# A change to a kernel

A Trainium2 kernel in Tile. Each change is traced through the code before it is run; then its result is given, and at the end why.

## The inputs

From the reference program:

~~~python
kernel_name = 'mk_prb_d2_jaxref_r8_4bf721'
~~~

The reference program's inputs, by name, type and shape:

~~~text
L0_attn_x: float32 [2, 1024, 512]
L0_attn_Wqkv: float32 [512, 384]
L0_attn_bqkv: float32 [384]
L0_attn_Wo: float32 [128, 512]
L0_attn_bo: float32 [512]
L0_ffn_W_res: float32 [16, 512]
L0_ffn_W_pre: float32 [4, 512]
L0_ffn_W_post: float32 [4, 512]
L0_ffn_H_res_base: float32 [4, 4]
L0_ffn_H_pre_base: float32 [4]
L0_ffn_H_post_base: float32 [4]
L0_ffn_gate: float32 [1]
L0_ffn_W_branch: float32 [128, 128]
L1_attn_Wq: float32 [4096, 512]
L1_attn_Wk_down: float32 [256, 512]
L1_attn_Wv_down: float32 [256, 512]
L1_attn_Wk_up: float32 [1024, 256]
L1_attn_Wv_up: float32 [1024, 256]
L1_attn_Wo: float32 [512, 4096]
L1_ffn_weight: float32 [512, 512]
L1_ffn_lora_A: float32 [8, 512, 16]
L1_ffn_lora_B: float32 [8, 16, 512]
L1_ffn_gw1: float32 [32, 512]
L1_ffn_gb1: float32 [32]
L1_ffn_ln_gamma: float32 [32]
L1_ffn_ln_beta: float32 [32]
L1_ffn_gw2: float32 [8, 32]
L1_ffn_gb2: float32 [8]
~~~

## The kernel

This version passes the check below.

~~~python
import math
from contextlib import ExitStack
import concourse.bass as bass
import concourse.tile as tile
from concourse import mybir
from concourse._compat import with_exitstack
F16 = mybir.dt.float16
F32 = mybir.dt.float32
AF = mybir.ActivationFunctionType
ALU = mybir.AluOpType
AX = mybir.AxisListType
PSUM = bass.MemoryType.PSUM
P = 128
S = 1024
NB = 2
NT = S // P
H = 512
NC = H // P
NH = 32
NG = 8
NEG = -1.0e30
CAPACITY = 768.0
LN_EPS = 1e-5
RMS_EPS = 1.1920929e-07
FB, HB, PB, LB = 6, 4, 3, 3
POOL_ROWS = ()
LP = (0, 1)
SK0, SKN, MX0, PH = 0, 128, 18, 16
PSCALE = 16384.0
@with_exitstack
def tile_model(ctx: ExitStack, tc: tile.TileContext, out: bass.AP, a: dict):
    nc = tc.nc
    V, A, G = nc.vector, nc.scalar, nc.gpsimd
    const = ctx.enter_context(tc.tile_pool(name="const", bufs=1))
    sb = ctx.enter_context(tc.tile_pool(name="sb", bufs=2))
    ps = ctx.enter_context(tc.tile_pool(name="ps", bufs=2, space=PSUM))
    count = [0]
    def T(tag, shape, dt=F32, bufs=None):
        count[0] += 1
        kw = {} if bufs is None else {"bufs": bufs}
        return sb.tile(shape, dt, tag=tag, name=f"{tag}_{count[0]}", **kw)
    def C(name, shape, dt=F32):
        return const.tile(shape, dt, tag=name, name=name)
    def PP(shape=(P, 512)):
        count[0] += 1
        return ps.tile(list(shape), F32, tag="pp", name=f"pp_{count[0]}", bufs=3)
    def bc(ap, axis, n):
        return ap.unsqueeze(axis).to_broadcast(
            [*ap.shape[:axis], n, *ap.shape[axis:]])
    PASSES = ((0, 0), (0, 1), (1, 0))
    def mm3(dst, pairs):
        n = len(pairs)
        for i, (lhs, rhs) in enumerate(pairs):
            for j, (l, r) in enumerate(PASSES):
                nc.tensor.matmul(dst, lhs(l), rhs(r),
                                 start=(i == 0 and j == 0),
                                 stop=(i == n - 1 and j == 2))
    def split_pool(stage, hl_hi, hl_lo, scale):
        G.tensor_scalar(stage, stage, scale, 1.0, ALU.mult, ALU.mult)
        G.tensor_scalar(hl_hi, stage, 1.0, 1.0, ALU.mult, ALU.mult)
        G.tensor_tensor(hl_lo, stage, hl_hi, ALU.subtract)
    def split_dve(src, hl_hi, hl_lo, scale):
        V.tensor_scalar(hl_hi, src, scale, None, ALU.mult)
        V.scalar_tensor_tensor(hl_lo, src, scale, hl_hi, ALU.mult, ALU.subtract)
    def evac(src, hl_hi, hl_lo, scale):
        A.activation(hl_hi, src, AF.Copy, scale=scale)
        return V.scalar_tensor_tensor(hl_lo, src, scale, hl_hi, ALU.mult, ALU.subtract)
    A.preload_act_table_set("natural_log_exp_and_others")
    mask = C("mask", [P, 512])
    G.memset(mask, 0.0)
    G.affine_select(mask[:, 384:512], mask[:, 384:512], [[-1, P]],
                    ALU.is_ge, NEG, base=0, channel_multiplier=1)
    ones = C("ones", [P, P], F16)
    G.memset(ones, 1.0)
    pm = C("pm", [P, 8])
    for e in range(8):
        G.memset(pm[:, e:e + 1], 8.0 - e)
    def bcast_rows(name, src, n):
        t = C(name, [P, n])
        nc.sync.dma_start(t, src.partition_broadcast(P))
        return t
    acc = {}
    def load_x(b):
        for t in range(NT):
            acc[b, t] = C(f"acc{b}_{t}", [P, H])
            nc.sync.dma_start(acc[b, t], a["x"][(b * NT + t) * P:(b * NT + t + 1) * P, :])
    load_x(0)
    w0 = T("cmp", [P, NC * 2 * S], F16, bufs=1)
    cut = [0]
    def part0(*shape):
        n = math.prod(shape)
        v = w0[:, cut[0]:cut[0] + n]
        cut[0] += n
        return v
    wqk0 = part0(NC, 2, 256).rearrange("p (c l n) -> p c l n", c=NC, l=2)
    wv0 = part0(NC, 2, 152).rearrange("p (c l n) -> p c l n", c=NC, l=2)
    wb0 = part0(2, P).rearrange("p (l n) -> p l n", l=2)
    wo0 = part0(2, H).rearrange("p (l n) -> p l n", l=2)
    st_v = T("P", [P, NC, 152], bufs=PB)
    nc.sync.dma_start(st_v[:, :, 0:128], a["Wqkv"][:, 256:384].rearrange("(c p) n -> p c n", p=P))
    nc.sync.dma_start(st_v[:, :, 128:152], a["Wcat"].rearrange("(c p) n -> p c n", p=P))
    base24 = bcast_rows("base24", a["base"], 24)
    st_qk = T("P", [P, NC, 256], bufs=PB)
    nc.sync.dma_start(st_qk, a["Wqkv"][:, 0:256].rearrange("(c p) n -> p c n", p=P))
    bqkv = C("bqkv", [P, 3])
    nc.sync.dma_start(bqkv, a["bqkv"].rearrange("(t p) -> p t", p=P))
    st_o = T("P", [P, 5 * P], bufs=PB)
    nc.sync.dma_start(st_o[:, 0:P], a["Wbranch"])
    nc.sync.dma_start(st_o[:, P:], a["Wo0"])
    bo_st = T("f2k", [1, H], bufs=FB)
    nc.sync.dma_start(bo_st, a["bo"].unsqueeze(0))
    gate = bcast_rows("gate", a["gate"], 1)
    load_x(1)
    gb1 = bcast_rows("gb1", a["gb1"], 32)
    gam = bcast_rows("gam", a["ln_gamma"], 32)
    bet = bcast_rows("bet", a["ln_beta"], 32)
    gb2 = bcast_rows("gb2", a["gb2"], 8)
    gw2 = bcast_rows("gw2", a["gw2"], 256)
    bo = C("bo", [1, 2, H], F16)
    row = C("row", [1, P], F16)
    G.memset(row, 32.0)
    gs = C("gs", [P, 2])
    def split_w0a():
        evac(st_v[:, :, 128:152], wv0[:, :, 0, 128:152], wv0[:, :, 1, 128:152], 256.0)
        evac(st_v[:, :, 0:128], wv0[:, :, 0, 0:128], wv0[:, :, 1, 0:128], 8.0)
    def split_w0b():
        evac(st_qk, wqk0[:, :, 0, :], wqk0[:, :, 1, :], 8.0)
        A.activation(bqkv, bqkv, AF.Copy, scale=32.0)
        split_pool(st_o[:, 0:P], wb0[:, 0], wb0[:, 1], 32.0)
        split_pool(st_o[:, P:], wo0[:, 0], wo0[:, 1], 32.0)
        split_pool(bo_st, bo[:, 0], bo[:, 1], 32.0)
        A.activation(gs[:, 1:2], gate, AF.Exp, scale=-1.0)
        V.tensor_scalar(gs[:, 0:1], gs[:, 1:2], 1.0, 4.0, ALU.add, ALU.mult)
        V.reciprocal(gs[:, 0:1], gs[:, 0:1])
        V.tensor_tensor(gs[:, 1:2], gs[:, 1:2], gs[:, 0:1], ALU.mult)
    last_pool, last_row = [None], [None]
    def rsqrt(y, ve, tag):
        t = T(tag, list(ve.shape), bufs=2)
        A.activation(t, ve, AF.Ln)
        A.activation(y, t, AF.Exp, scale=-0.5)
        V.tensor_tensor(t, y, y, ALU.mult)
        V.tensor_tensor(t, t, ve, ALU.mult)
        V.tensor_scalar(t, t, -0.5, 1.5, ALU.mult, ALU.add)
        V.tensor_tensor(y, y, t, ALU.mult)
    def layernorm(b, tag):
        mv = C(f"mv{tag}{b}", [P, NT, 2])
        rs = C(f"rs{tag}{b}", [P, 3, NT])
        return mv, rs
    def layernorm_tiles(b, mv, rs, ts):
        ve = T("ve", [P, NT], bufs=2)
        sl = slice(ts[0], ts[-1] + 1)
        for t in ts:
            st = T("bnst", [P, 6], bufs=2)
            V.bn_stats(st, acc[b, t])
            V.bn_aggr(mv[:, t, :], st)
        V.tensor_scalar(ve[:, sl], mv[:, sl, 1], LN_EPS, None, ALU.add)
        rsqrt(rs[:, 0, sl], ve[:, sl], "rs")
        V.tensor_scalar(rs[:, 2, sl], rs[:, 0, sl], 4.0, None, ALU.mult)
        V.scalar_tensor_tensor(rs[:, 1, sl], mv[:, sl, 0], -1.0, rs[:, 2, sl],
                               ALU.mult, ALU.mult)
    def normed_T(b, mv, rs, t, dst, pool):
        xn = T("f2k", [P, NC, P], bufs=FB)
        xf = xn.rearrange("p c d -> p (c d)")
        hl = T("h2k", [P, NC, 2, P], F16, bufs=HB)
        if pool:
            G.tensor_scalar(xf, acc[b, t], rs[:, 2, t:t + 1], rs[:, 1, t:t + 1], ALU.mult, ALU.add)
        else:
            V.tensor_scalar(xf, acc[b, t], rs[:, 2, t:t + 1], rs[:, 1, t:t + 1], ALU.mult, ALU.add)
        A.activation(hl[:, :, 0, :], xn, AF.Copy)
        eng = G if pool else V
        lo = eng.tensor_tensor(hl[:, :, 1, :], xn, hl[:, :, 0, :], ALU.subtract)
        if pool:
            last_pool[0] = lo
        nc.sync.dma_start_transpose(dst, hl.rearrange("p c l d -> p (c l d)"))
    def proj_T(w, xT, half):
        p = PP()
        sl = slice(4 * half, 4 * half + 4)
        mm3(p, [(lambda l, c=c: w(c, l), lambda r, c=c: xT[:, sl, 2 * c + r, :])
                for c in range(NC)])
        return p
    def rows_scores(Q, K, i, causal):
        W = P * (i + 1) if causal else S
        pieces = [(0, W)] if W <= 512 else [(0, W // 2), (W // 2, W // 2)]
        got = []
        for o, w in pieces:
            count[0] += 1
            pt = ps.tile([P, 512], F32, tag="s", name=f"s_{count[0]}", bufs=3)
            mm3(pt[:, :w], [(lambda l: Q[:, l, i * P:(i + 1) * P],
                             lambda r: K[:, r, o:o + w])])
            got.append((o, w, pt))
        return got
    def rows_exp(pieces, causal, scale):
        W = pieces[-1][0] + pieces[-1][1]
        Pm = T("P", [P, S], bufs=PB)
        nm = T("nm", [P, 2], bufs=4)
        last = None
        for k, (o, w, pt) in enumerate(pieces):
            first = 1.0e30 if last is None else last
            if causal and o + w == W:
                last_row[0] = V.tensor_tensor_reduce(Pm[:, o:o + w], pt[:, :w], mask[:, 512 - w:],
                                       -scale, first, ALU.add, ALU.min,
                                       nm[:, k:k + 1])
            else:
                last_row[0] = V.tensor_scalar(Pm[:, o:o + w], pt[:, :w], -scale, first,
                                ALU.mult, ALU.min, accum_out=nm[:, k:k + 1])
            last = nm[:, k:k + 1]
        r = T("r", [P, 2], bufs=4)
        A.activation(Pm[:, :W], Pm[:, :W], AF.Exp, bias=last, scale=-1.0,
                     accum_out=r[:, 0:1])
        return Pm, r, W
    def rows_hi(Pm, r, W, pool):
        V.reciprocal(r[:, 1:2], r[:, 0:1])
        V.tensor_scalar(r[:, 1:2], r[:, 1:2], PSCALE, None, ALU.mult)
        hl = T("Phl", [P, NT, 2, P], F16, bufs=LB)
        p3 = Pm[:, :W].rearrange("p (j k) -> p j k", k=P)
        if pool:
            A.activation(Pm[:, :W], Pm[:, :W], AF.Copy, scale=r[:, 1:2])
            A.activation(hl[:, :W // P, 0, :], p3, AF.Copy)
        else:
            A.activation(hl[:, :W // P, 0, :], p3, AF.Copy, scale=r[:, 1:2])
        return hl
    def rows_lo(Pm, r, W, pool, hl, dst):
        n = W // P
        p3 = Pm[:, :W].rearrange("p (j k) -> p j k", k=P)
        if pool:
            G.tensor_tensor(hl[:, :n, 1, :], p3, hl[:, :n, 0, :], ALU.subtract)
        else:
            V.scalar_tensor_tensor(hl[:, :n, 1, :], p3, r[:, 1:2], hl[:, :n, 0, :],
                                   ALU.mult, ALU.subtract)
        nc.sync.dma_start_transpose(dst[:, 0:2 * n, :],
                                    hl[:, :n].rearrange("p j l k -> p (j l k)"))
    pending = []
    def row_step(Q, K, i, causal, scale, dst, pool):
        if Q is not None:
            pieces = rows_scores(Q, K, i, causal)
        if pending:
            *what, d = pending.pop()
            old = (*what, rows_hi(*what), d)
        else:
            old = None
        if Q is not None:
            pending.append((*rows_exp(pieces, causal, scale), pool, dst()))
        if old:
            rows_lo(*old)
    def attn_out(Vh, PT, half, causal):
        count[0] += 1
        p = ps.tile([P, 4, P], F32, tag="av", name=f"av_{count[0]}", bufs=2)
        nj = 4 * half + 4 if causal else NT
        for j in range(nj):
            q0 = max(0, j - 4 * half) if causal else 0
            for k, (l, r) in enumerate(PASSES):
                nc.tensor.matmul(p[:, q0:, :], Vh(j, l), PT[:, q0:, 2 * j + r, :],
                                 start=(j == 0 and k == 0),
                                 stop=(j == nj - 1 and k == 2))
        return p
    SC0 = 1.0 / (math.sqrt(128.0) * 1024.0)
    logit, Hm = {}, {}
    def front0(b):
        mv, rs = layernorm(b, "a")
        xT = T("xT", [P, NT, 2 * NC, P], F16, bufs=1)
        layernorm_tiles(b, mv, rs, range(NT))
        if b == 0:
            split_w0a()
        for t in range(NT):
            normed_T(b, mv, rs, t, xT[:, t], b == 1 or t % 2 == 1)
        ms = T("rms", [P, NT], bufs=2)
        V.tensor_tensor(ms, rs[:, 0], rs[:, 0], ALU.mult)
        V.tensor_tensor(ms, ms, mv[:, :, 1], ALU.mult)
        V.tensor_scalar(ms, ms, RMS_EPS, None, ALU.add)
        rf = T("rf", [P, NT], bufs=2)
        rsqrt(rf, ms, "rs")
        V.tensor_scalar(rf, rf, 1.0 / 1024.0, None, ALU.mult)
        lg = C(f"lg{b}", [P, NT, 24])
        Vh = T("V", [P, NT, 2, P], F16, bufs=2)
        for t in range(NT):
            p = PP()
            mm3(p[:, :152], [(lambda l, c=c: xT[:, t, 2 * c + l, :],
                              lambda r, c=c: wv0[:, c, r, :]) for c in range(NC)])
            evac(p[:, 0:128], Vh[:, t, 0, :], Vh[:, t, 1, :], 1.0)
            V.scalar_tensor_tensor(lg[:, t, :], p[:, 128:152], rf[:, t:t + 1], base24,
                                   ALU.mult, ALU.add)
        logit[b] = lg
        hh = C(f"hh{b}", [P, NT, 2, 4])
        l4 = lg[:, :, 16:24].rearrange("p t (k n) -> p t k n", k=2)
        h4 = hh
        mx = T("hmx", [P, NT, 2], bufs=1)
        V.tensor_reduce(mx, l4, AX.X, ALU.max)
        V.tensor_tensor(h4, l4, bc(mx, 3, 4), ALU.subtract)
        A.activation(h4, h4, AF.Exp)
        V.tensor_reduce(mx, h4, AX.X, ALU.add)
        V.reciprocal(mx, mx)
        V.tensor_tensor(h4, h4, bc(mx, 3, 4), ALU.mult)
        V.tensor_scalar(hh[:, :, 1, :], hh[:, :, 1, :], 1.0 / 128.0, None, ALU.mult)
        if b == 0:
            split_w0b()
        Q = T("Q", [P, 2, S], F16, bufs=2)
        K = T("K", [P, 2, S], F16, bufs=2)
        for half in range(2):
            sl = slice(512 * half, 512 * half + 512)
            for k, dst in ((0, Q), (1, K)):
                p = proj_T(lambda c, l: wqk0[:, c, l, k * P:(k + 1) * P], xT, half)
                A.activation(dst[:, 0, sl], p, AF.Identity, bias=bqkv[:, k:k + 1])
                V.scalar_tensor_tensor(dst[:, 1, sl], p, bqkv[:, k:k + 1],
                                       dst[:, 0, sl], ALU.add, ALU.subtract)
        return Q, K, Vh, xT, hh, rs
    def branch0(b, xT, hh):
        y4s = []
        for t in range(NT):
            p = PP((P, 4, P))
            for n in range(4):
                mm3(p[:, n], [(lambda l: xT[:, t, 2 * n + l, :], lambda r: wb0[:, r, :])])
            y4 = T("AO", [P, 4, P], bufs=8)
            for n in range(4):
                A.activation(y4[:, n], p[:, n], AF.Copy, scale=hh[:, t, 0, n:n + 1])
            y4s.append(y4)
        return y4s
    def branch0_add(b, t, y4, hh):
        G.tensor_tensor(y4[:, 0:2], y4[:, 0:2], y4[:, 2:4], ALU.add)
        y = T("y", [P, P], bufs=2)
        G.tensor_tensor(y, y4[:, 0], y4[:, 1], ALU.add)
        G.tensor_tensor(y4, bc(y, 1, 4), bc(hh[:, t, 1, :], 2, P), ALU.mult)
        af = acc[b, t]
        G.tensor_tensor(af, af, y4.rearrange("p i c -> p (i c)"), ALU.add)
    def attn0(b, Q, K, Vh):
        for half in range(2):
            PT = T("PTb", [P, 4, 2 * NT, P], F16, bufs=1)
            for i in range(4 * half, 4 * half + 4):
                row_step(Q, K, i, False, SC0, lambda: PT[:, i % 4], i % 2 in LP)
            row_step(None, None, None, None, None, None, None)
            p = attn_out(lambda j, l: Vh[:, j, l, :], PT, half, False)
            p = p.rearrange("p a b -> p (a b)")
            ao = T("f2k", [P, 512], bufs=FB)
            bv = bqkv[:, 2:3]
            V.tensor_scalar(ao, p, 1.0 / PSCALE, bv, ALU.mult, ALU.add)
            hl = T("wo", [P, 2, 512], F16, bufs=4)
            split_dve(ao, hl[:, 0], hl[:, 1], 1.0)
            for q in range(4):
                t = 4 * half + q
                p = PP()
                for r in range(2):
                    nc.tensor.matmul(p, row, bo[:, r], start=(r == 0), stop=False)
                for k, (l, r) in enumerate(PASSES):
                    nc.tensor.matmul(p, hl[:, l, q * P:(q + 1) * P], wo0[:, r, :],
                                     start=False, stop=(k == 2))
                V.scalar_tensor_tensor(acc[b, t], p, 1.0 / 1024.0, acc[b, t],
                                       ALU.mult, ALU.add)
    def sinkhorn(b, lg):
        Z = T("Z", [P, NT, 4, 4], bufs=1)
        Kt = T("Kt", [P, NT, 4, 4], bufs=1)
        M = T("M", [P, NT, 4, 4], bufs=1)
        aa = T("aa", [P, NT, 4], bufs=1)
        bb = T("bb", [P, NT, 4], bufs=1)
        f2 = lambda x: x.rearrange("p t i j -> p (t i) j")
        f1 = lambda x: x.rearrange("p t i -> p (t i)")
        cols = lambda x: x.rearrange("p t i j -> p t j i")
        def over_i(x):
            return bc(x, 2, 4)
        def over_j(x):
            return bc(f1(x), 2, 4)
        V.tensor_scalar(Z.rearrange("p t i j -> p t (i j)"), lg[:, :, 0:16], 10.0, None, ALU.mult)
        yield
        V.tensor_reduce(aa, Z, AX.X, ALU.max)
        V.tensor_tensor(f2(Z), f2(Z), over_j(aa), ALU.subtract)
        A.activation(M, Z, AF.Exp)
        V.tensor_reduce(aa, M, AX.X, ALU.add)
        A.activation(aa, aa, AF.Ln)
        V.tensor_tensor(f2(Z), f2(Z), over_j(aa), ALU.subtract)
        V.tensor_reduce(bb, cols(Z), AX.X, ALU.max)
        V.tensor_tensor(Z, Z, over_i(bb), ALU.subtract)
        A.activation(M, Z, AF.Exp)
        V.tensor_reduce(bb, cols(M), AX.X, ALU.add)
        A.activation(bb, bb, AF.Ln)
        V.tensor_tensor(Z, Z, over_i(bb), ALU.subtract)
        A.activation(Kt, Z, AF.Exp)
        yield
        fresh = True
        for it in range(1, 50):
            if fresh:
                V.tensor_reduce(aa, Kt, AX.X, ALU.add)
            else:
                V.tensor_tensor(M, Kt, over_i(bb), ALU.mult)
                V.tensor_reduce(aa, M, AX.X, ALU.add)
            fresh = False
            V.reciprocal(aa, aa)
            V.tensor_tensor(f2(M), f2(Kt), over_j(aa), ALU.mult)
            V.tensor_reduce(bb, cols(M), AX.X, ALU.add)
            V.reciprocal(bb, bb)
            if it == 25:
                A.activation(aa, aa, AF.Ln)
                A.activation(bb, bb, AF.Ln)
                V.tensor_tensor(f2(Z), f2(Z), over_j(aa), ALU.add)
                V.tensor_tensor(Z, Z, over_i(bb), ALU.add)
                A.activation(Kt, Z, AF.Exp)
                fresh = True
            yield
        V.tensor_tensor(M, M, over_i(bb), ALU.mult)
        Hm[b] = C(f"Hm{b}", [P, NT, 4, 4])
        V.tensor_scalar(Hm[b], M, gs[:, 0:1], None, ALU.mult)
        for n in range(4):
            V.tensor_scalar(Hm[b][:, :, n, n], Hm[b][:, :, n, n], gs[:, 1:2], None, ALU.add)
    def mix0(b, t, rs, pool):
        xr = T("f2k", [P, H], bufs=FB)
        nc.sync.dma_start(xr, a["x"][(b * NT + t) * P:(b * NT + t + 1) * P, :])
        G.tensor_scalar(xr, xr, rs[:, 2, t:t + 1], rs[:, 1, t:t + 1], ALU.mult, ALU.add)
        for j in range(NC):
            xj = xr[:, j * P:(j + 1) * P]
            if pool:
                m = T("f2k", [P, H], bufs=FB)
                for i in range(NC):
                    A.activation(m[:, i * P:(i + 1) * P], xj, AF.Copy, scale=Hm[b][:, t, i, j:j + 1])
                G.tensor_tensor(acc[b, t], acc[b, t], m, ALU.add)
                continue
            for i in range(NC):
                d = acc[b, t][:, i * P:(i + 1) * P]
                V.scalar_tensor_tensor(d, xj, Hm[b][:, t, i, j:j + 1], d, ALU.mult, ALU.add)
    SC1 = 1.0 / (math.sqrt(128.0) * 128.0)
    xT1, cmp, last_lat = {}, {}, [None]
    def lat_weights():
        wl = T("PTa", [P, 4, 2, NC, P], F16, bufs=1)
        for mc in range(4):
            st = T("f2k", [P, NC, P], bufs=FB)
            nc.gpsimd.dma_start(st, a["Wlat"][mc])
            split_pool(st, wl[:, mc, 0], wl[:, mc, 1], 32.0)
        return wl
    def lat_block(b, wl, th):
        p = proj_T(lambda c, l: wl[:, l, c, :], xT1[b], th)
        return p
    def lat_evac(b, mc, th, p):
        cm = cmp[b]
        for hh in range(2):
            h = 2 * mc + hh
            for par in range(2):
                src = p[hh * 64:hh * 64 + 64, :].rearrange("p (m a e) -> p e a m", a=4, e=2)[:, par]
                dst = cm[par * 64:par * 64 + 64, :, :, h * P + 64 * th:h * P + 64 * th + 64]
                last_lat[0] = evac(src, dst[:, :, 0, :], dst[:, :, 1, :], 0.125)
    def latents(b, wl=None):
        cmp[b] = T("cmp", [P, NC, 2, S], F16, bufs=1)
        if wl is not None:
            for th in range(2):
                for mc in range(4):
                    lat_evac(b, mc, th, lat_block(b, wl[:, mc], th))
            return
        for mc in range(4):
            st = T("f2k", [P, NC, P], bufs=FB)
            nc.gpsimd.dma_start(st, a["Wlat"][mc])
            w1 = T("wq", [P, 2, NC, P], F16, bufs=2)
            split_pool(st, w1[:, 0], w1[:, 1], 32.0)
            for th in range(2):
                lat_evac(b, mc, th, lat_block(b, w1, th))
    def load_w(tag, src, scale, bufs):
        st = T("f2k", [P, 512], bufs=FB)
        nc.gpsimd.dma_start(st, src)
        hl = T(tag, [P, 2, 512], F16, bufs=bufs)
        split_pool(st, hl[:, 0], hl[:, 1], scale)
        return hl
    def kv(b, g):
        w = load_w("h2k", a["Wup"][g], 32.0, HB).rearrange("p l (s c d) -> p l s c d", s=2, c=2)
        cm = cmp[b]
        K = T("K", [P, 2, S], F16, bufs=2)
        for half in range(2):
            sl = slice(512 * half, 512 * half + 512)
            p = PP()
            mm3(p, [(lambda l, c=c: w[:, l, 0, c, :],
                     lambda r, c=c: cm[:, c, r, sl]) for c in range(2)])
            evac(p, K[:, 0, sl], K[:, 1, sl], 1.0 / 64.0)
        Vh = T("V", [P, 2, NT, P], F16, bufs=2)
        for half in range(2):
            p = PP((P, 4, P))
            for q in range(4):
                t = 4 * half + q
                mm3(p[:, q], [(lambda l, c=c: cm[:, 2 + c, l, t * P:(t + 1) * P],
                               lambda r, c=c: w[:, r, 1, c, :]) for c in range(2)])
            sl = slice(4 * half, 4 * half + 4)
            evac(p, Vh[:, 0, sl], Vh[:, 1, sl], 1.0 / 64.0)
        return K, Vh
    def qproj_w(b, h):
        return load_w("wq", a["Wq"][h], 32.0, 2).rearrange("p l (c d) -> p l c d", c=NC)
    def qproj(b, w, Q, half):
        p = proj_T(lambda c, l: w[:, l, c, :], xT1[b], half)
        sl = slice(512 * half, 512 * half + 512)
        evac(p, Q[:, 0, sl], Q[:, 1, sl], 0.125)
    def wo_block(b, t, AOs, wos, last):
        p = PP()
        q0 = (t % 4) * P
        mm3(p, [(lambda l, q=q: AOs[q][:, l, q0:q0 + P],
                 lambda r, q=q: wos[q][:, r, :]) for q in range(4)])
        V.scalar_tensor_tensor(acc[b, t], p, 1.0 / 256.0, acc[b, t], ALU.mult, ALU.add)
        if last:
            nc.scalar.dma_start(out[(b * NT + t) * P:(b * NT + t + 1) * P, :], acc[b, t])
    def head_av(Vh, PT, half):
        p = attn_out(lambda j, l: Vh[:, l, j, :], PT, half, True)
        ao = T("AO", [P, 2, 512], F16, bufs=8)
        evac(p.rearrange("p a b -> p (a b)"), ao[:, 0], ao[:, 1], 1.0 / PSCALE)
        return ao
    def layer1_attn(extra):
        N = NB * NH
        fill = {}
        def at(h, s, f):
            h, s = h + s // NT, s % NT
            fill.setdefault((h, s), []).append(f)
        kvs, Qs, PTs, AOs, wos, qw = {}, {}, {}, {}, {}, {}
        def load_q(h):
            qw[h] = qproj_w(h // NH, h % NH)
        def q_half(h, half):
            if half == 0:
                Qs[h] = T("Q", [P, 2, S], F16, bufs=2)
            qproj(h // NH, qw[h], Qs[h], half)
        def av(h, half):
            AOs[h, half] = head_av(kvs[h // 4][1], PTs[h, half], half)
        def load_wo(h):
            n = h % NH
            wos[h] = load_w("wo", a["WoT"][n * P:(n + 1) * P, :], 32.0, 4)
        def wo(g, t):
            hs = range(4 * g, 4 * g + 4)
            wo_block(g // NG, t, [AOs[h, t // 4] for h in hs], [wos[h] for h in hs],
                     g % NG == NG - 1)
        def kv_next(g):
            kvs[g] = kv(g // NG, g % NG)
        kv_next(0)
        load_q(0)
        q_half(0, 0)
        q_half(0, 1)
        load_q(1)
        for h in range(N):
            new = (h + 1) % NH == 0
            if h + 2 < N:
                at(h, 6, lambda h=h: load_q(h + 2))
            if h + 1 < N:
                at(h, 6 if new else 1, lambda h=h: q_half(h + 1, 0))
                at(h, 7 if new else 4, lambda h=h: q_half(h + 1, 1))
            at(h, 7, lambda h=h: av(h, 0))
            at(h, 12, lambda h=h: av(h, 1))
            if h % 4 == 2 and h + 2 < N:
                at(h, 12 if h % NH == NH - 2 else 3, lambda h=h: kv_next(h // 4 + 1))
            if h % 4 == 3:
                g = h // 4
                for t in range(4):
                    at(h, 8 + t, lambda g=g, t=t: wo(g, t))
                for t in range(4):
                    at(h, 13 + t, lambda g=g, t=t: wo(g, 4 + t))
                for q in range(4):
                    at(h, 4 - q, lambda q=q, g=g: load_wo(4 * g + q))
        for k, fs in extra.items():
            fill[k] = fs + fill.get(k, [])
        for h in range(N + 2):
            for s in range(NT):
                if h < N:
                    if s == 0:
                        PTs[h, 0] = T("PTa", [P, 4, NT, P], F16, bufs=1)
                    if s == 4:
                        PTs[h, 1] = T("PTb", [P, 4, 2 * NT, P], F16, bufs=1)
                    row_step(Qs[h], kvs[h // 4][0], s, True, SC1,
                             lambda: PTs[h, s // 4][:, s % 4], s in POOL_ROWS and h < PH)
                elif pending:
                    row_step(None, None, None, None, None, None, None)
                for f in fill.pop((h, s), []):
                    f()
        assert not fill
    ohs, wts = {}, {}
    def gating_w():
        st = T("f2k", [P, NC, 32], bufs=FB)
        nc.gpsimd.dma_start(st, a["gw1T"])
        hl = C("gw1", [P, NC, 2, 32], F16)
        split_dve(st, hl[:, :, 0, :], hl[:, :, 1, :], 32.0)
        return hl
    def gating(b, gw1, xts):
        p = PP((P, NT, 32))
        for t in range(NT):
            xt = xts(t)
            mm3(p[:, t], [(lambda l, c=c: xt[:, 2 * c + l, :],
                           lambda r, c=c: gw1[:, c, r, :]) for c in range(NC)])
        h = T("f2k", [P, NT, 32], bufs=FB)
        sq = T("f2k", [P, NT, 32], bufs=FB)
        m = T("gm", [P, NT], bufs=1)
        rs = T("grs", [P, NT], bufs=1)
        V.scalar_tensor_tensor(h, p, 1.0 / 128.0, bc(gb1, 1, NT), ALU.mult, ALU.add)
        V.tensor_reduce(m, h, AX.X, ALU.add)
        V.tensor_scalar(m, m, 1.0 / 32.0, None, ALU.mult)
        V.tensor_tensor(h, h, bc(m, 2, 32), ALU.subtract)
        V.tensor_tensor(sq, h, h, ALU.mult)
        V.tensor_reduce(m, sq, AX.X, ALU.add)
        V.tensor_scalar(m, m, 1.0 / 32.0, LN_EPS, ALU.mult, ALU.add)
        rsqrt(rs, m, "rs")
        V.tensor_tensor(h, h, bc(rs, 2, 32), ALU.mult)
        V.tensor_tensor(h, h, bc(gam, 1, NT), ALU.mult)
        V.tensor_tensor(h, h, bc(bet, 1, NT), ALU.add)
        V.tensor_scalar(h, h, 0.0, None, ALU.max)
        gt = T("gt", [P, NT, 8], bufs=1)
        for e in range(8):
            V.tensor_tensor(sq, h, bc(gw2[:, e * 32:(e + 1) * 32], 1, NT), ALU.mult)
            V.tensor_reduce(gt[:, :, e], sq, AX.X, ALU.add)
        V.tensor_tensor(gt, gt, bc(gb2, 1, NT), ALU.add)
        oh = C(f"oh{b}", [P, NT, 2, 8])
        tv = T("tv", [P, 2, NT], bufs=1)
        eq = T("eq", [P, NT, 8], bufs=1)
        for k in range(2):
            V.tensor_reduce(tv[:, k], gt, AX.X, ALU.max)
            V.tensor_tensor(eq, gt, bc(tv[:, k], 2, 8), ALU.is_equal)
            V.tensor_tensor(eq, eq, bc(pm, 1, NT), ALU.mult)
            V.tensor_reduce(m, eq, AX.X, ALU.max)
            V.tensor_tensor(oh[:, :, k, :], eq, bc(m, 2, 8), ALU.is_equal)
            if k == 0:
                V.scalar_tensor_tensor(gt, oh[:, :, 0, :], NEG, gt, ALU.mult, ALU.add)
        tg = C(f"tg{b}", [P, 2, NT])
        V.tensor_tensor(tg[:, 1], tv[:, 1], tv[:, 0], ALU.subtract)
        A.activation(tg[:, 1], tg[:, 1], AF.Exp)
        V.tensor_scalar(m, tg[:, 1], 1.0, None, ALU.add)
        V.reciprocal(tg[:, 0], m)
        V.tensor_tensor(tg[:, 1], tg[:, 1], tg[:, 0], ALU.mult)
        cs = T("cs", [P, 16], bufs=2)
        V.tensor_reduce(cs, oh.rearrange("p t k e -> p (k e) t"), AX.X, ALU.add)
        ch = C(f"ch{b}", [P, 16], F16)
        V.tensor_copy(ch, cs)
        ohs[b] = (oh, tg, ch)
    def weights_of():
        p = PP()
        for b in range(NB):
            nc.tensor.matmul(p[:, :16], ones, ohs[b][2], start=(b == 0), stop=(b == NB - 1))
        al = C("al", [P, 16])
        V.tensor_scalar(al, p[:, :16], CAPACITY, None, ALU.is_le)
        for b in range(NB):
            oh, tg, _ = ohs[b]
            w = C(f"wt{b}", [P, NT, 8])
            u = T("wtu", [P, NT, 8], bufs=1)
            for k, d in ((0, w), (1, u)):
                V.tensor_tensor(d, oh[:, :, k, :], bc(tg[:, k], 2, 8), ALU.mult)
                V.tensor_tensor(d, d, bc(al[:, 8 * k:8 * k + 8], 1, NT), ALU.mult)
            V.tensor_tensor(w, w, u, ALU.add)
            wts[b] = w
    ffw = {}
    def ffn_w():
        w = T("cmp", [P, 6, 2, H], F16, bufs=1)
        parts = [(a["WmT"][c * P:(c + 1) * P, :], 64.0) for c in range(NC)]
        parts += [(a["loraA"], 4.0), (a["loraB"], 16.0)]
        for k, (src, scale) in enumerate(parts):
            st = T("f2k", [P, H], bufs=FB)
            nc.gpsimd.dma_start(st, src)
            split_pool(st, w[:, k, 0], w[:, k, 1], scale)
            ffw["ABCDEF"[k]] = w[:, k]
    def ffn_block(b, t):
        xT = xT1[b]
        pa = PP()
        la = ffw["E"].rearrange("p l (c d) -> p l c d", c=NC)
        mm3(pa[:, :P], [(lambda l, c=c: xT[:, t, 2 * c + l, :],
                         lambda r, c=c: la[:, r, c, :]) for c in range(NC)])
        tw = T("tw", [P, 8, 16], bufs=2)
        V.scalar_tensor_tensor(tw, pa[:, :P].rearrange("p (e r) -> p e r", r=16), 1.0 / 16.0,
                               bc(wts[b][:, t, :], 2, 16), ALU.mult, ALU.mult)
        hl = T("twhl", [P, 2, P], F16, bufs=2)
        split_dve(tw.rearrange("p e r -> p (e r)"), hl[:, 0], hl[:, 1], 1.0)
        tT = T("twT", [P, 2, P], F16, bufs=2)
        nc.sync.dma_start_transpose(tT, hl.rearrange("p l d -> p (l d)"))
        p = PP()
        mm3(p, [(lambda l, c=c: xT[:, t, 2 * c + l, :],
                 lambda r, c=c: ffw["ABCD"[c]][:, r, :]) for c in range(NC)]
            + [(lambda l: tT[:, l, :], lambda r: ffw["F"][:, r, :])])
        V.scalar_tensor_tensor(acc[b, t], p, 1.0 / 256.0, acc[b, t], ALU.mult, ALU.add)
    f0, ln1 = {}, {}
    f0[0] = front0(0)
    with tc.high_priority():
        for _ in sinkhorn(0, logit[0]):
            pass
    wl = lat_weights()
    attn0(0, *f0[0][:3])
    y4s = branch0(0, *f0[0][3:5])
    for t in range(NT):
        branch0_add(0, t, y4s[t], f0[0][4])
    f0[1] = front0(1)
    y4s = branch0(1, *f0[1][3:5])
    attn0(1, *f0[1][:3])
    def new_xT(b):
        xT1[b] = T("xT", [P, NT, 2 * NC, P], F16, bufs=1)
    def xT_tile(b, t, pool):
        normed_T(b, *ln1[b], t, xT1[b][:, t], pool)
    def tile_of(b, t):
        d = T("h2k", [P, 2 * NC, P], F16, bufs=HB)
        normed_T(b, *ln1[b], t, d, True)
        return d
    new_xT(0)
    ln1[0] = layernorm(0, "b")
    for k in range(2):
        ts = range(4 * k, 4 * k + 4)
        for t in ts:
            mix0(0, t, f0[0][5], t % 2 == 1)
        layernorm_tiles(0, *ln1[0], ts)
        for t in ts:
            xT_tile(0, t, t % 2 == 1)
    latents(0, wl)
    with tc.issue_after(last_pool[0].ins):
        for t in range(NT):
            branch0_add(1, t, y4s[t], f0[1][4])
    gw1 = gating_w()
    chain = sinkhorn(1, logit[1])
    with tc.issue_after(last_lat[0].ins):
        next(chain)
    def late_norm():
        ln1[1] = layernorm(1, "b")
        layernorm_tiles(1, *ln1[1], range(NT))
    extra = {}
    def put(h, s, f):
        extra.setdefault((h + s // NT, s % NT), []).append(f)
    def chain_step():
        with tc.issue_after(last_row[0].ins):
            next(chain, None)
    for k in range(51):
        put(0, SK0 + k * SKN // 51, chain_step)
    for t in range(NT):
        put(MX0, 4 * t, lambda t=t: mix0(1, t, f0[1][5], True))
    put(MX0 + 4, 1, late_norm)
    put(2, 0, lambda: gating(0, gw1, lambda t: xT1[0][:, t]))
    put(MX0 + 6, 0, lambda: gating(1, gw1, lambda t: tile_of(1, t)))
    put(MX0 + 8, 0, weights_of)
    put(30, 4, lambda: new_xT(1))
    for t in range(NT):
        put(30, 4 + t // 2, lambda t=t: xT_tile(1, t, t % 2 == 1))
    put(31, 1, lambda: latents(1))
    for b in range(NB):
        put(32 * b + 28, 0, ffn_w)
        for t in range(NT):
            put(32 * b + 29, t, lambda b=b, t=t: ffn_block(b, t))
    layer1_attn(extra)
def kernel(**inputs):
    import numpy as np
    import concourse.bacc as bacc
    from concourse.bass_utils import run_bass_kernel_spmd
    g = {k: np.asarray(v) for k, v in inputs.items()}
    c = np.ascontiguousarray
    kd = g["L1_attn_Wk_down"].reshape(NG, 32, H)
    vd = g["L1_attn_Wv_down"].reshape(NG, 32, H)
    lat = np.concatenate([kd, vd], axis=1).reshape(4, P, NC, P)
    up = np.stack([g["L1_attn_Wk_up"].reshape(NG, P, 2, P),
                   g["L1_attn_Wv_up"].reshape(NG, P, 2, P)])
    arrays = {
        "x": g["L0_attn_x"].reshape(NB * S, H),
        "Wqkv": g["L0_attn_Wqkv"],
        "bqkv": g["L0_attn_bqkv"],
        "Wo0": g["L0_attn_Wo"],
        "bo": g["L0_attn_bo"],
        "Wcat": np.concatenate([g["L0_ffn_W_res"], g["L0_ffn_W_pre"], g["L0_ffn_W_post"]]).T,
        "base": np.concatenate([g["L0_ffn_H_res_base"].reshape(-1), g["L0_ffn_H_pre_base"],
                                g["L0_ffn_H_post_base"]]),
        "gate": g["L0_ffn_gate"],
        "Wbranch": g["L0_ffn_W_branch"],
        "Wq": g["L1_attn_Wq"].reshape(NH, P, NC, P).transpose(0, 3, 2, 1).reshape(NH, P, H),
        "Wlat": lat.transpose(0, 3, 2, 1),
        "Wup": up.transpose(1, 4, 0, 3, 2).reshape(NG, P, H),
        "WoT": g["L1_attn_Wo"].T,
        "WmT": g["L1_ffn_weight"].T,
        "loraA": g["L1_ffn_lora_A"].transpose(1, 0, 2).reshape(NC, P, P).transpose(1, 0, 2).reshape(P, H),
        "loraB": g["L1_ffn_lora_B"].reshape(P, H),
        "gw1T": g["L1_ffn_gw1"].reshape(32, NC, P).transpose(2, 1, 0),
        "gb1": g["L1_ffn_gb1"],
        "ln_gamma": g["L1_ffn_ln_gamma"],
        "ln_beta": g["L1_ffn_ln_beta"],
        "gw2": g["L1_ffn_gw2"].reshape(-1),
        "gb2": g["L1_ffn_gb2"],
    }
    nc = bacc.Bacc("TRN2", target_bir_lowering=False, num_devices=1)
    feed, aps = {}, {}
    for name, v in arrays.items():
        feed[f"in_{name}"] = c(v)
        aps[name] = nc.dram_tensor(f"in_{name}", feed[f"in_{name}"].shape, F32,
                                   kind="ExternalInput").ap()
    out = nc.dram_tensor("out_0", (NB * S, H), F32, kind="ExternalOutput").ap()
    with tile.TileContext(nc, schedule_with_timeline_sim=True) as tc:
        tile_model(tc, out, aps)
    r = run_bass_kernel_spmd(nc, [feed], core_ids=[0])
    return r.results[0]["out_0"].reshape(NB, S, H)
~~~

## The check

Each version is built for the chip and then run in the instruction-level simulator with its race detector on. The run must end, and the outputs must be finite and agree with the reference within bounds. A version can fail by a data race, a semaphore race, a deadlock, NaN or inf, wrong values, a read of memory that it has not written, or a refusal by the build. The simulator fills memory that was never written with NaN and refuses most reads of bytes that still belong to an earlier tile. Tile gives a tile its slot at its first write; tiles of one tag take their slots in the order in which the code first writes them, while other ready work may be reordered; a deadlock over slots is found when the kernel is built. The race detector takes semaphore waits and drains, with what follows from them, as order. Queue order serves between TensorE's matmuls and transposes, except in the row-tile case below; on another engine it does not order a compute instruction's write after an earlier compute instruction's read, whatever the distance. It also counts as data races, when nothing orders them, two engines on one PSUM bank and 32-partition quadrant, reads included; two matmuls from different row tiles of one tiling mode into one bank and quadrant; and two Pool instructions in which different Q7 cores both read or both write the same 16 partitions, the cores being counted from each operand's start partition. A wait on an engine's compute instruction covers its earlier compute instructions. Most reads of SBUF or PSUM bytes last written under another tensor's name are refused, padding included.

## Change 1, to the kernel above

~~~diff
--- before.py
+++ after.py
@@ -373,25 +373,34 @@
         V.tensor_tensor(Z, Z, over_i(bb), ALU.subtract)
         A.activation(Kt, Z, AF.Exp)
         yield
-        fresh = True
+        def sums(d, x, rows):
+            if b == 0:
+                V.tensor_reduce(d, x if rows else cols(x), AX.X, ALU.add)
+            elif rows:
+                G.tensor_tensor(h2, x[:, :, :, 0:2], x[:, :, :, 2:4], ALU.add)
+                G.tensor_tensor(d, h2[:, :, :, 0], h2[:, :, :, 1], ALU.add)
+            else:
+                h3 = h2.rearrange("p t i j -> p t (i j)").rearrange("p t (k j) -> p t k j", k=2)
+                G.tensor_tensor(h3, x[:, :, 0:2, :], x[:, :, 2:4, :], ALU.add)
+                G.tensor_tensor(d, h3[:, :, 0, :], h3[:, :, 1, :], ALU.add)
+            V.reciprocal(d, d)
+        E = V if b == 0 else G
+        h2 = T("h2", [P, NT, 4, 2], bufs=1)
+        x = Kt
         for it in range(1, 50):
-            if fresh:
-                V.tensor_reduce(aa, Kt, AX.X, ALU.add)
-            else:
-                V.tensor_tensor(M, Kt, over_i(bb), ALU.mult)
-                V.tensor_reduce(aa, M, AX.X, ALU.add)
-            fresh = False
-            V.reciprocal(aa, aa)
-            V.tensor_tensor(f2(M), f2(Kt), over_j(aa), ALU.mult)
-            V.tensor_reduce(bb, cols(M), AX.X, ALU.add)
-            V.reciprocal(bb, bb)
+            if x is not Kt:
+                E.tensor_tensor(M, Kt, over_i(bb), ALU.mult)
+            sums(aa, x, True)
+            x = M
+            E.tensor_tensor(f2(M), f2(Kt), over_j(aa), ALU.mult)
+            sums(bb, M, False)
             if it == 25:
                 A.activation(aa, aa, AF.Ln)
                 A.activation(bb, bb, AF.Ln)
                 V.tensor_tensor(f2(Z), f2(Z), over_j(aa), ALU.add)
                 V.tensor_tensor(Z, Z, over_i(bb), ALU.add)
                 A.activation(Kt, Z, AF.Exp)
-                fresh = True
+                x = Kt
             yield
         V.tensor_tensor(M, M, over_i(bb), ALU.mult)
         Hm[b] = C(f"Hm{b}", [P, NT, 4, 4])
@@ -667,7 +676,6 @@
         branch0_add(0, t, y4s[t], f0[0][4])
     f0[1] = front0(1)
     y4s = branch0(1, *f0[1][3:5])
-    attn0(1, *f0[1][:3])
     def new_xT(b):
         xT1[b] = T("xT", [P, NT, 2 * NC, P], F16, bufs=1)
     def xT_tile(b, t, pool):
@@ -686,6 +694,7 @@
         for t in ts:
             xT_tile(0, t, t % 2 == 1)
     latents(0, wl)
+    attn0(1, *f0[1][:3])
     with tc.issue_after(last_pool[0].ins):
         for t in range(NT):
             branch0_add(1, t, y4s[t], f0[1][4])
~~~

### Trace

1. The diff, hunk by hunk.
   - Hunk 1, `sinkhorn`: adds `sums`, an engine choice `E = V if b == 0 else G`, and a new tile `h2` with tag "h2", shape [P, 8, 4, 2] F32, bufs=1 (256 bytes per partition). `x` replaces `fresh`. It touches `Kt`, `M`, `aa`, `bb`, `h2`; for b=1 the sums and products move to Pool.
   - Hunk 2: removes `attn0(1, *f0[1][:3])` from just after `branch0(1, ...)`.
   - Hunk 3: puts the same call after `latents(0, wl)` and before `branch0_add(1, ...)`. Tags used by the moved call: "PTb", "P", "Phl", "nm", "r", "f2k", "wo", and PSUM tags "s", "av", "pp". It reads `Q`, `K`, `Vh`, `bqkv`, `row`, `bo` and `wo0`.

2. Hunk 1, loop logic. In trip 1 `x` is `Kt`, so no product is made, and `sums(aa, Kt, True)` sums over j and takes the reciprocal, as before. Then `x = M`, the product `M = Kt*aa` is made, and `sums(bb, M, False)` sums over i and takes the reciprocal. In trip 2 `x is not Kt` holds, so `M = Kt*bb` is made first, then summed. At trip 25 `aa` and `bb` are reciprocals when Ln is taken, `Kt` is rebuilt, and `x = Kt` makes trip 26 start fresh. Trip 49 leaves `M = Kt*aa` and `bb` for the final `V.tensor_tensor(M, M, over_i(bb), ALU.mult)`. The values match the old loop up to rounding. The yields are still 1 + 1 + 49 = 51, so the 52 `next` calls (one, then 51) exhaust the generator and `Hm[1]` is made.

3. Hunk 1, shapes. Rows: `x[:, :, :, 0:2]` is [P, 8, 4, 2], the shape of `h2`; `h2[:, :, :, 0]` is [P, 8, 4], the shape of `aa`. Columns: `h3` views the eight values of each t as [k=2, j=4]; `x[:, :, 0:2, :]` is [P, 8, 2, 4]. Then `h3[:, :, 0, :] + h3[:, :, 1, :]` gives rows (0+2)+(1+3) for each j, [P, 8, 4]. Both are right sums.

4. Hunk 1, engine legality. Are all Pool operands in SBUF? `Kt`, `M`, `aa`, `bb`, `h2` come from the `sb` pool, and the Trainium skill's PSUM page bars Pool only from PSUM. ALU add and mult in `tensor_tensor` on Pool already appear in `branch0_add`, broadcasts included. Reciprocals stay on VectorE.

5. Hunk 1, written bytes and cores. `h2` is fully written (all 64 elements, in either view) before each read. For b=0 it is never touched, so nothing reads it. Every Pool operand starts at partition 0 and spans 128, so core k always handles partitions 16k to 16k+15; no two cores meet. V to G crossings on `aa` and `bb` are data dependencies on tiles, which Tile waits on. `issue_after(last_row[0].ins)` adds edges only on that instruction's engine, VectorE, so Pool work gets none, and none is needed. This hunk is clean, and 256 bytes is small growth.

6. Hunk 3, sources of the moved reads. `Q`, `K`, `Vh` of batch 1 hold slots of two-buffer tags, and the next users are `kv_next(0)` and `q_half(0, 0)` in `layer1_attn`, still later. `bqkv`, `row` and `bo` are const. What of `wo0`? It is `part0(2, H)`, a view of `w0`, and `w0 = T("cmp", [P, NC * 2 * S], F16, bufs=1)`. Its range is elements 2048+1216+256 = 3520 to 4544 of that single tile.

7. The "cmp" tag. Users in code order: `w0`, then `cmp[b] = T("cmp", [P, NC, 2, S], F16, bufs=1)` in `latents(0, wl)`, later `ffn_w`, and so on. One slot serves them. `cmp[0]` gets the slot at its first write, in `lat_evac`: `evac(src, dst[:, :, 0, :], ...)`. That needs `w0` released, which depends on every accessor of `w0`. Before the change the last accessor, `wo0[:, r, :]` inside `attn0(1)`, was written ahead of `latents(0, wl)`. Now it comes after it. So the first write of `cmp[0]` waits for the matmuls of `attn0(1)`.

8. Can `attn0(1)` simply be scheduled ahead, since ready work may be reordered? Its scores use tag "s" and its output tag "av", which `latents` does not use, so those can run. The projection, however, does `p = PP()`, tag "pp", bufs=3. Tiles of one tag are first written in code order. `latents(0, wl)` runs 2 values of `th` by 4 of `mc`, so 8 "pp" tiles from `proj_T` come first.

9. By hand: lat tile 1 (th=0, mc=0) fills one pp slot, tile 2 (mc=1) a second, tile 3 (mc=2) a third. Tile 4 (mc=3) needs one of them released. Release of tile 1 needs its `lat_evac`, which writes `cmp[0]` and is stuck on `w0`. The first "pp" tile of `attn0(1)` is the ninth from the start of `latents`, so it cannot be first written. Hence `wo0` is not read, `w0` is not released, `cmp[0]` has no slot, and the three pp slots stay occupied. The cycle closes on every schedule.

10. Could another path free something? Earlier "pp" users (`front0(1)`, `branch0(1)`) precede `latents` and only release what they hold. Nothing else rewrites `w0`, and `wo0` has no copy elsewhere: the matmul reads `wo0[:, r, :]` directly. Could it instead show as a stale read of `wo0`? The release of `w0` follows all its accessors, so `cmp[0]` cannot take those bytes early; the outcome is a wait, not a read of another tile's data.

11. Remaining tags around the move. "xT" bufs=1: batch 1's front tile is last read in `branch0(1)`, still ahead of `new_xT(0)`, and `attn0` does not read it. "PTa" holds `wl`, not used by `attn0`. "PTb" is used by `attn0(1)` before `layer1_attn`. "AO" keeps the eight `y4s` tiles until `branch0_add(1)`, which follows `attn0(1)` as before. `acc[1, t]` keeps its order of updates. No second fault appears.

12. Weighing: the sinkhorn rewrite traces clean. The moved call breaks the life of `w0`: `latents(0, wl)` needs the only "cmp" slot, while the last reader of that slot needs a "pp" slot queued behind the tiles of `latents`. Neither can proceed on any schedule, and such a cycle over slots is found at build time. The forecast is a deadlock.

Verdict before the run: it deadlocks (chance of passing: 3 in 100).

### Result

The version deadlocked.

~~~text
DeadlockException: Deadlock detected!
Tile cmp_266_2004 (needed by I-2018, InstActivation from kernel.py::66) is waiting for a slot of tag 'cmp' of pool 'sb' (bufs=1); all of that tag's slots are held by cmp_1_97.
Tile pp_270_2068 (needed by I-2069, InstMatmult from kernel.py::55) is waiting for a slot of tag 'pp' of pool 'ps' (bufs=3); all of that tag's slots are held by pp_267_2005, pp_268_2026, pp_269_2047.
Tile wq_412_2811 (needed by I-2813, InstTensorScalarPtr from kernel.py::60) is waiting for a slot of tag 'wq' of pool 'sb' (bufs=2); all of that tag's slots are held by wq_362_2592, wq_367_2629.
If the tiles on a line above must be live at the same time, raise bufs= for their tag or give some of them another tag.
  line 774, in kernel: with tile.TileContext(nc, schedule_with_timeline_sim=True) as tc:
~~~

## Trying a fix

Step 9 found it: cmp_266 is the new latents slot, cmp_1_97 is w0, pp_267 to pp_269 are its stuck blocks and pp_270 the fourth; wq_412 likely waits downstream. Storing wo0 outside w0, under tag "wo", keeps the moved call; the other w0 views are last read earlier.

~~~diff
--- before.py
+++ after.py
@@ -96,5 +96,5 @@
     wv0 = part0(NC, 2, 152).rearrange("p (c l n) -> p c l n", c=NC, l=2)
     wb0 = part0(2, P).rearrange("p (l n) -> p l n", l=2)
-    wo0 = part0(2, H).rearrange("p (l n) -> p l n", l=2)
+    wo0 = T("wo", [P, 2, H], F16, bufs=4)
     st_v = T("P", [P, NC, 152], bufs=PB)
     nc.sync.dma_start(st_v[:, :, 0:128], a["Wqkv"][:, 256:384].rearrange("(c p) n -> p c n", p=P))
~~~

The last reads of w0 now precede latents(0, wl), so cmp_266 can take its slot and the pp tiles drain. The 2048-byte wo0 fits the existing four "wo" slots, with no added space. It holds one until attn0(1) ends, leaving three for the hl tiles, each released before load_wo needs all four. A later fault hidden by the deadlock, such as in the Pool sums, remains the main risk. Chance of passing: 85 in 100.

The patched version passed the check.

The pass confirms that moving `wo0` out of `w0` cures the fault for the check, with the moved call kept; the patched version was not run on a chip. It also ran the sinkhorn rewrite, though no run tested that hunk alone. Given up is one of the four "wo" slots until the attention of batch 1 ends. The other views of `w0` need no mending: they are last read before `latents(0, wl)`.

## Why change 1 failed

The rule is the check's and the builder's: tiles of one tag are first written in code order, and a slot frees only after all accesses to its tile, through any view. A cycle of such waits is refused at build time. Before the change, code order kept these waits free of a cycle: the last read of `wo0` in `attn0(1)` stood ahead of `latents(0, wl)`, and so did the "pp" tiles of `attn0(1)`.

On a chip. The build stops while the instructions are being ordered, so no program exists and nothing reaches a chip.

The trace in hindsight. Steps 7 to 9 decided it: the last reader of `w0` came after the first write of `cmp[0]`, and the three "pp" slots filled before the fourth of eight blocks. The patched version bears this out, since changing only where `wo0` is stored was enough.

The trace did not foresee the "wq" line. It follows from the same cycle: `load_q(2)` waits for the tiles of `load_q(0)` and `load_q(1)`, whose reader `qproj` needs "pp" tiles queued behind those of `latents`.

The build that stopped ran nothing of the sinkhorn rewrite; the patched version runs it unchanged and passes, which agrees with steps 2 to 5.

To carry over. When a call is moved past the first write of a later tile that needs an earlier tile's slot, list every view cut from the earlier tile and check that its last reader needs neither a result of work that waits for that later tile nor a slot, such as a PSUM tag's, that only such work can free.
